# A change to a kernel

A Trainium2 kernel in raw Bass. Each change is traced through the code before it is run; then its result is given, and at the end why.

## The inputs

From the reference program:

~~~python
kernel_name = 'mk_xattn_ffn_d1_seqx_r8_9f8753'
~~~

The reference program's inputs, by name, type and shape:

~~~text
x: float32 [8, 256, 128]
ctx_512: float32 [8, 1601, 64]
L0_xattn_Wq: float32 [128, 128]
L0_xattn_bq: float32 [128]
L0_xattn_Wk: float32 [64, 128]
L0_xattn_bk: float32 [128]
L0_xattn_Wv: float32 [64, 128]
L0_xattn_bv: float32 [128]
L0_ffn_norm_weight: float32 [128]
L0_ffn_router_w: float32 [8, 128]
L0_ffn_sw1: float32 [128, 512]
L0_ffn_sb1: float32 [512]
L0_ffn_sw2: float32 [512, 128]
L0_ffn_sb2: float32 [128]
L0_ffn_ew1: float32 [8, 128, 512]
L0_ffn_eb1: float32 [8, 512]
L0_ffn_ew2: float32 [8, 512, 128]
L0_ffn_eb2: float32 [8, 128]
~~~

## The kernel

This version passes the check below. Parts that the changes do not touch are left out, as marked.

~~~python
from contextlib import ExitStack
import concourse.bass as bass
from concourse import mybir
F32 = mybir.dt.float32
F32R = mybir.dt.float32r
ALU = mybir.AluOpType
ACT = mybir.ActivationFunctionType
AX = mybir.AxisListType.X
P = 128
def wait(eng, sem, value):
    if not (isinstance(value, int) and value <= 0):
        eng.wait_ge(sem, value)
class Chain:
    def __init__(self, eng, sem):
        self.eng, self.sem, self.base, self.n = eng, sem, 0, 0
    def step(self, ins):
        ins.then_inc(self.sem, 1)
        self.n += 1
        self.eng.wait_ge(self.sem, self.base + self.n)
    def enter(self, i, per_round):
        self.first, self.per_round = self.n, per_round
        self.base = (i - 1) * per_round
    def leave(self, rounds):
        assert self.n == self.first + self.per_round, (self.n - self.first, self.per_round)
        self.base, self.n = 0, self.first + rounds * self.per_round
def xattn_moe_kernel(nc, x, ctx, Wq, bq, Wk, bk, Wv, bv, nw, router_w, sw1, sb1, sw2, sb2,
                     ew1, eb1, ew2, eb2, out):
    B, LQ, D = x.shape
    NK, KD = ctx.shape[1:]
    E, _, H = ew1.shape
    T = B * LQ
    NT = T // P
    HB = H // P
    KT = NK // P
    TAIL = NK - KT * P
    TAILE = TAIL + TAIL % 2
    NKT = KT + 1
    NE = E + 1
    CH = 512
    NC = T // CH
    BLK = NE * HB
    PAIRS = B // 2
    assert D == P and LQ == 2 * P and 2 * KD == P and T % CH == 0 and B % 2 == 0
    GROUPS = [(a, min(a + 4, NKT)) for a in range(0, NKT, 4)]
    NG = len(GROUPS)
    def tile_rows(j):
        return P if j < KT else TAIL
    xt = x.rearrange("b (s p) d -> p (b s) d", p=P)
    ot = out.rearrange("b (s p) d -> p (b s) d", p=P)
    comb_d = nc.dram_tensor("comb_scratch", (E, T), F32, kind="Internal").ap()
    with ExitStack() as st:
        def sb(name, shape, dt=F32, ctx_=None):
            return (ctx_ or st).enter_context(nc.sbuf_tensor(name, shape, dt))
        def sem(name):
            return st.enter_context(nc.semaphore(name))
# ... lines 56 to 60 left out
        ident = sb("ident", [P, P])
# ... lines 62 to 67 left out
        rwTl = sb("rwTl", [P, E], F32R)
        ph1 = ExitStack()
        craw = [sb(f"craw{u}", [P, NKT, KD], F32, ph1) for u in range(2)]
        cnat = [sb(f"cnat{u}", [P, NKT, 2 * KD], F32R, ph1) for u in range(2)]
        cT = [sb(f"cT{u}", [P, KT * P + TAILE], F32R, ph1) for u in range(2)]
        probs = [sb(f"probs{s}", [P, NK + NK % 2], F32, ph1) for s in range(2)]
        pTh = sb("pTh", [P, NKT, LQ], F32R, ph1)
        pTl = sb("pTl", [P, NKT, LQ], F32R, ph1)
        wraw = [sb(f"wraw{u}", [P, 2 * H], F32, ph1) for u in range(2)]
        xn = sb("xn", [P, 2, D], F32, ph1)
        yn = sb("yn", [P, 2, D], F32, ph1)
        xnT = sb("xnT", [P, LQ], F32, ph1)
        qh = [sb(f"qh{u}", [P, LQ], F32R, ph1) for u in range(2)]
        ql = [sb(f"ql{u}", [P, LQ], F32R, ph1) for u in range(2)]
        oT = sb("oT", [P, LQ], F32, ph1)
        st6 = sb("st6", [P, NT, 6], F32, ph1)
        st6b = sb("st6b", [P, 2, 6], F32, ph1)
        mv1 = sb("mv1", [P, NT, 2], F32, ph1)
# ... lines 86 to 96 left out
        rows = sb("rows", [BLK + 4, P], F32, ph1)
        wq_s = sb("wq_s", [P, D], F32, ph1)
        wk_s = sb("wk_s", [KD, D], F32, ph1)
        wv2 = sb("wv2", [P, D], F32, ph1)
        rw_s = sb("rw_s", [E, D], F32, ph1)
        bvB = sb("bvB", [P, D], F32, ph1)
        wqT = sb("wqT", [P, D], F32, ph1)
# ... lines 104 to 125 left out
        ps = st.enter_context(nc.psum_tensor("ps", [P, 8, 512], F32))
        S = ps[:, 0:4, :].rearrange("p a b -> p (a b)")
        PT = [ps[:, 4, :], ps[:, 5, :]]
        PV = ps[:, 6, 0:LQ]
        MI = ps[:, 7, :]
        CT = [ps[:, 6, :], ps[:, 7, :]]
        x_in0, x_in1, setup_in = sem("x_in0"), sem("x_in1"), sem("setup_in")
        ctx_in = [sem("ctx_in0"), sem("ctx_in1")]
        w_in = [sem("w_in0"), sem("w_in1")]
        consts = sem("consts")
        setT, setT_out = sem("setT"), sem("setT_out")
        setM, setM_out = sem("setM"), sem("setM_out")
        c_hi, w_hi = sem("c_hi"), sem("w_hi")
        c_split = sem("c_split")
# ... lines 140 to 142 left out
        ln1, ln2 = sem("ln1"), sem("ln2")
        cT_full, cT_out = sem("cT_full"), sem("cT_out")
        xnT_full, xnT_out = sem("xnT_full"), sem("xnT_out")
        q_full, qh_out, q_out = sem("q_full"), sem("qh_out"), sem("q_out")
        s_done = sem("s_done")
        bias_done = sem("bias_done")
        exp_done = sem("exp_done")
        pt_full, pth_out, ptl_out = sem("pt_full"), sem("pth_out"), sem("ptl_out")
        pv_done, oT_out = sem("pv_done"), sem("oT_out")
        o_done, x1_out = sem("o_done"), sem("x1_out")
        yT_full, yTh_out, yT_out = sem("yT_full"), sem("yTh_out"), sem("yT_out")
# ... lines 154 to 163 left out
        block = st.enter_context(nc.Block())
        @block.sync
        def _(sp):
            def load_ctx(b, u):
                nc.sync.dma_start(craw[u][:, 0:KT, :], ctx[b, 0:KT * P, :].rearrange("(p j) d -> p j d", j=KT)).then_inc(ctx_in[u], 16)
                nc.sync.dma_start(craw[u][0:TAIL, KT, :], ctx[b, KT * P:NK, :]).then_inc(ctx_in[u], 16)
            def load_weights(w1, w2, u):
                nc.sync.dma_start(wraw[u][:, 0:H], w1).then_inc(w_in[u], 16)
                nc.sync.dma_start(wraw[u][:, H:2 * H].rearrange("p (j o) -> p j o", j=HB),
                                  w2.rearrange("(j p) o -> p j o", p=P)).then_inc(w_in[u], 16)
            nc.sync.dma_start(xa[:, 0:4, :], xt[:, 0:4, :]).then_inc(x_in0, 16)
            nc.sync.dma_start(wq_s[:], Wq).then_inc(setup_in, 16)
            nc.sync.dma_start(wk_s[:], Wk).then_inc(setup_in, 16)
            nc.sync.dma_start(rows[0:E * HB, :], eb1.rearrange("e (j p) -> (e j) p", p=P)).then_inc(setup_in, 16)
            nc.sync.dma_start(rows[E * HB:BLK, :], sb1.rearrange("(j p) -> j p", p=P)).then_inc(setup_in, 16)
            for r, v in ((BQ, bq), (BK, bk), (NW, nw), (SB2, sb2)):
                nc.sync.dma_start(rows[r:r + 1, :], v.rearrange("(a p) -> a p", a=1)).then_inc(setup_in, 16)
            nc.sync.dma_start(rw_s[:], router_w).then_inc(setup_in, 16)
            nc.sync.dma_start(wv2[0:KD, :], Wv).then_inc(setup_in, 16)
            nc.sync.dma_start(wv2[KD:P, :], Wv).then_inc(setup_in, 16)
            nc.sync.dma_start(bvB[:], bv.partition_broadcast(P)).then_inc(setup_in, 16)
            nc.sync.dma_start(eb2s[:], eb2).then_inc(setup_in, 16)
            sp.wait_ge(consts, 1)
            load_ctx(0, 0)
            load_ctx(1, 1)
            nc.sync.dma_start(xa[:, 4:NT, :], xt[:, 4:NT, :]).then_inc(x_in1, 16)
            load_weights(sw1, sw2, 0)
            load_weights(ew1[0], ew2[0], 1)
            def batch(b, u, last):
                if not last:
                    wait(sp, c_split, b + 1)
                    load_ctx(b + 2, u)
                if not (last and u == 1):
                    wait(sp, w_split, b + 1)
                    load_weights(ew1[b + 1], ew2[b + 1], u)
            batch(0, 0, False)
            batch(1, 1, False)
            with sp.Fori(1, PAIRS - 1) as i:
                batch(2 * i, 0, False)
                batch(2 * i + 1, 1, False)
            batch(B - 2, 0, True)
            batch(B - 1, 1, True)
            sp.wait_ge(combT_out, 1)
            nc.sync.dma_start(comb_d, combT[:]).then_inc(comb_st, 16)
            sp.wait_ge(comb_st, 16)
            sp.wait_ge(w_split, NE)
            nc.sync.dma_start(cb[:, :, 0:CH], comb_d[:, 0:CH].partition_broadcast(P)).then_inc(cb_in0, 16)
            for c in range(1, NC):
                nc.sync.dma_start(cb[:, :, c * CH:(c + 1) * CH],
                                  comb_d[:, c * CH:(c + 1) * CH].partition_broadcast(P)).then_inc(cb_in1, 16)
            with sp.Fori(0, NC) as c:
                sp.wait_ge(outs_out, c + 1)
                nc.sync.dma_start(ot[:, bass.ts(c, CH // P), :], outs[:]).then_inc(out_st, 16)
            sp.wait_ge(out_st, 16 * NC)
        @block.gpsimd
        def _(pool):
# ... lines 220 to 228 left out
            ch.step(gp.memset(mhalf[:], -0.5))
            def split_ctx(b, k):
                pool.wait_ge(c_hi, b + 1)
                gp.tensor_tensor(cnat[k][:, :, KD:2 * KD], craw[k][:], cnat[k][:, :, 0:KD].bitcast(F32),
                                 ALU.subtract).then_inc(c_split, 1)
            def split_weights(n, e, u):
                pool.wait_ge(w_hi, n + 1)
                gp.tensor_tensor(Wl[:, e, :], wraw[u][:], Wh[:, e, :].bitcast(F32), ALU.subtract).then_inc(w_split, 1)
            def norm1(b):
                wait(pool, xnT_full, b)
                t = bass.ts(b, 2)
                ch.step(gp.tensor_tensor(xn[:], xa[:, t, :], mv1[:, t, 0:1].broadcast_to([P, 2, D]), ALU.subtract))
                gp.tensor_tensor(xn[:], xn[:], rstd1[:, 1, t].unsqueeze(2).broadcast_to([P, 2, D]),
                                 ALU.mult).then_inc(ln1, 1)
                gp.tensor_tensor(xa[:, t, :], xa[:, t, :],
                                 bvB[:].unsqueeze(1).broadcast_to([P, 2, D]), ALU.add).then_inc(xb_out, 1)
# ... lines 245 to 258 left out
            split_ctx(0, 0)
            pool.wait_ge(stats1, 1)
            ch.step(gp.tensor_tensor(rstd1[:, 0, :], mv1[:, :, 1], eps1[:], ALU.add))
            ch.step(gp.tensor_tensor(rstd1[:, 1, :], rstd1[:, 0, :], mhalf[:], ALU.pow))
            pool.wait_ge(setup_in, 16 * 13)
            norm1(0)
            norm1(1)
            def cycle(b, k):
                if not (isinstance(b, int) and b == B - 1):
                    split_ctx(b + 1, 1 - k)
                if not (isinstance(b, int) and b >= B - 2):
                    norm1(b + 2)
                if not (isinstance(b, int) and b < 2):
                    norm2(b - 2)
                split_weights(b, E if isinstance(b, int) and b == 0 else b - 1, k)
            cycle(0, 0)
            cycle(1, 1)
            with pool.Fori(1, PAIRS - 1) as i:
# ... lines 277 to 299 left out
        def _(act):
# ... lines 301 to 307 left out
            def ctx_groups(b, k, gs):
                for g in gs:
                    j0, j1 = GROUPS[g]
                    act.wait_ge(cT_full, NG * b + g + 1)
                    w = (j1 - j0) * P if j1 <= KT else TAILE
                    a.copy(cT[k][:, j0 * P:j0 * P + w], CT[g % 2][:, 0:w]).then_inc(cT_out, 1)
            def queriesT(b):
                act.wait_ge(xnT_full, b + 1)
                a.copy(xnT[:], MI[:, 0:LQ]).then_inc(xnT_out, 1)
            def queries(b, k):
                act.wait_ge(q_full, b + 1)
                a.activation(qh[k][:], MI[:, 0:LQ], ACT.Identity, bias=bqk[:, 0:1]).then_inc(qh_out, 1)
            def ctx_hi(b, k):
                wait(act, ctx_in[k], (b + (2 - k)) * 16)
                wait(act, pv_done, b - 1)
                a.copy(cnat[k][:, :, 0:KD], craw[k][:]).then_inc(c_hi, 1)
            def weights_hi(n, e, u):
                wait(act, w_in[u], (n + (2 - u)) * 16)
                a.copy(Wh[:, e, :], wraw[u][:]).then_inc(w_hi, 1)
            def exps(g, k, s):
                act.wait_ge(bias_done, g + 1)
                a.activation(probs[s][:, 0:1024], S[:, 0:1024], ACT.Exp, bias=nbias[s][:],
                             accum_out=rsum[k][:, s, 0:1]).then_inc(exp_done, 1)
                a.activation(probs[s][:, 1024:NK], S[:, 1024:NK], ACT.Exp, bias=nbias[s][:],
                             accum_out=rsum[k][:, s, 1:2]).then_inc(exp_done, 1)
            def prob_groups(g, s, ns):
                for n in ns:
                    j0, j1 = GROUPS[n]
                    act.wait_ge(pt_full, NG * g + n + 1)
                    r = tile_rows(j1 - 1)
                    a.copy(pTh[0:r, j0:j1, s * P:(s + 1) * P],
                           PT[n % 2][0:r, 0:(j1 - j0) * P].rearrange("p (a b) -> p a b", b=P)).then_inc(pth_out, 1)
            def attn_out(b):
                act.wait_ge(pv_done, b + 1)
                a.copy(oT[:], PV).then_inc(oT_out, 1)
            def normedT(b):
                act.wait_ge(yT_full, b + 1)
                a.activation(xTh[:, bass.ts(b, LQ)], MI[:, 0:LQ], ACT.Copy, scale=cols[:, NW:NW + 1]).then_inc(yTh_out, 1)
            ctx_hi(0, 0)
            ctx_groups(0, 0, range(NG))
            act.wait_ge(bqk_out, 1)
            for b in range(2):
                queriesT(b)
                queries(b, b)
            exps(0, 0, 0)
            def cycle(b, k):
                last = isinstance(b, int) and b == B - 1
                if not last:
                    ctx_hi(b + 1, 1 - k)
                prob_groups(2 * b, 0, (0, 1))
                if not last:
                    ctx_groups(b + 1, 1 - k, (0, 1))
                exps(2 * b + 1, k, 1)
                if not last:
                    ctx_groups(b + 1, 1 - k, (2, 3))
                prob_groups(2 * b, 0, (2, 3))
                prob_groups(2 * b + 1, 1, (0, 1))
                if not last:
                    exps(2 * b + 2, 1 - k, 0)
                more = not (isinstance(b, int) and b >= B - 2)
                prob_groups(2 * b + 1, 1, (2, 3))
                if more:
                    queriesT(b + 2)
                    queries(b + 2, k)
                weights_hi(b, E if isinstance(b, int) and b == 0 else b - 1, k)
                attn_out(b)
                if not (isinstance(b, int) and b < 2):
                    normedT(b - 2)
            cycle(0, 0)
            cycle(1, 1)
            with act.Fori(1, PAIRS - 1) as i:
                cycle(2 * i, 0)
                cycle(2 * i + 1, 1)
            cycle(B - 2, 0)
            cycle(B - 1, 1)
            weights_hi(B, B - 1, 0)
            normedT(B - 2)
            normedT(B - 1)
            act.wait_ge(lg_full, 1)
            a.activation(pr[:].rearrange("p t e -> p (t e)"), MI[:, 0:NT * E], ACT.Exp, scale=-1.0).then_inc(nexp, 1)
            act.wait_ge(combT_full, 1)
            a.copy(combT[:], S[0:E, 0:T]).then_inc(combT_out, 1)
            def relus(c):
                for m in range(BLK):
                    j = m % HB
                    act.wait_ge(up_done, BLK * c + m + 1)
                    wait(act, split_out, BLK * c + m - 1)
                    a.activation(rl[m % 2][:], ps[:, j, :], ACT.Relu, bias=cols[:, B1 + m:B1 + m + 1]).then_inc(relu_out, 1)
# ... lines 396 to 399 left out
        def _(pe):
            mm, tr = nc.tensor.matmul, nc.tensor.transpose
            pe.wait_ge(consts, 2)
            pe.wait_ge(setup_in, 16 * 13)
            tr(ps[:, 0, 0:D], wq_s[:], ident[:]).then_inc(setT, 1)
            tr(ps[:, 1, 0:KD], wk_s[:], ident[0:KD, 0:KD]).then_inc(setT, 1)
            tr(ps[:, 2, 0:BLK + 4], rows[:], ident[0:BLK + 4, 0:BLK + 4]).then_inc(setT, 1)
            tr(ps[:, 3, 0:E], rw_s[:], ident[0:E, 0:E]).then_inc(setT, 1)
            pe.wait_ge(setT_out, 6)
            mm(ps[:, 0, 0:2 * KD + 1], wqT[:], wk2T[:], start=True, stop=True).then_inc(setM, 1)
            mm(ps[:, 1, 0:1], wk2T[:, 0:2 * KD], cols[:, BQ:BQ + 1], start=True, stop=True).then_inc(setM, 1)
            mm(ps[:, 2, 0:1], bqrep[:], cols[:, BK:BK + 1], start=True, stop=True).then_inc(setM, 1)
            def ctx_groups(b, k):
                pe.wait_ge(c_split, b + 1)
                for g, (j0, j1) in enumerate(GROUPS):
                    if g == 0:
                        wait(pe, oT_out, b - 1)
                    elif g == 1 and not (isinstance(b, int) and b == 0):
                        wait(pe, q_out, b + 1)
                        wait(pe, yT_out, b - 3)
                    elif g > 1:
                        pe.wait_ge(cT_out, NG * b + g - 1)
                    for j in range(j0, j1):
                        r = P if j < KT else TAILE
                        last = tr(CT[g % 2][:, (j - j0) * P:(j - j0) * P + r],
                                  cnat[k][0:r, j, :].bitcast(F32), ident[0:r, 0:r])
                    last.then_inc(cT_full, 1)
            def queriesT(b):
                pe.wait_ge(ln1, b + 1)
                wait(pe, x1_out, b - 2)
                wait(pe, q_out, b)
                for s in range(2):
                    last = tr(MI[:, s * P:(s + 1) * P], xn[:, s, :], ident[:])
                last.then_inc(xnT_full, 1)
            def queries(b):
                pe.wait_ge(xnT_out, b + 1)
                mm(MI[:, 0:LQ], wqk[:, 0:2 * KD], xnT[:], start=True, stop=True)
                for s in range(2):
                    last = mm(MI[:, LQ + s:LQ + s + 1], xnT[:, s * P:(s + 1) * P], wqk[:, 2 * KD:2 * KD + 1],
                              start=True, stop=True)
                last.then_inc(q_full, 1)
            def scores(g, b, k, s):
                if s == 0:
                    pe.wait_ge(q_out, b + 1)
                for n, (j0, j1) in enumerate(GROUPS):
                    if n % 2 == 0:
                        wait(pe, exp_done, 2 * g - 1 + n // 2)
                    if s == 0:
                        pe.wait_ge(cT_out, NG * b + n + 1)
                    a0 = j0 * P
                    w = (j1 - j0) * P if j1 <= KT else TAILE
                    mm(S[:, a0:a0 + w], qh[k][:, s * P:(s + 1) * P], cT[k][:, a0:a0 + w], start=True, stop=False)
                    last = mm(S[:, a0:a0 + w], ql[k][:, s * P:(s + 1) * P], cT[k][:, a0:a0 + w], start=False, stop=True)
                    if n % 2 == 1:
                        last.then_inc(s_done, 1)
            def turns(g, s, ns):
                if ns[0] == 0:
                    pe.wait_ge(exp_done, 2 * g + 2)
                for n in ns:
                    j0, j1 = GROUPS[n]
                    wait(pe, ptl_out, NG * g + n - 1)
                    for j in range(j0, j1):
                        r = tile_rows(j)
                        last = tr(PT[n % 2][0:r, (j - j0) * P:(j - j0 + 1) * P],
                                  probs[s][:, j * P:j * P + r], ident[:])
                    last.then_inc(pt_full, 1)
            def attend(b, k, ns):
                for n in ns:
                    j0, j1 = GROUPS[n]
                    pe.wait_ge(ptl_out, NG * (2 * b + 1) + n + 1)
                    if n == 0:
                        wait(pe, oT_out, b)
                        pe.wait_ge(cT_out, ctx_copied(b))
                    for j in range(j0, j1):
                        r = tile_rows(j)
                        mm(PV, cnat[k][0:r, j, :], pTh[0:r, j, :], start=(j == 0), stop=False)
                        last = mm(PV, cnat[k][0:r, j, :], pTl[0:r, j, :], start=False, stop=(j == NKT - 1))
                if ns[-1] == NG - 1:
                    last.then_inc(pv_done, 1)
            def ctx_copied(b):
                return NG * B if isinstance(b, int) and b == B - 1 else NG * (b + 2)
            def project(b):
                pe.wait_ge(oT_out, b + 1)
                wait(pe, yT_out, b - 1)
                for s in range(2):
                    last = mm(MI[:, s * P:(s + 1) * P], oT[:, s * P:(s + 1) * P], wv2[:], start=True, stop=True)
                last.then_inc(o_done, 1)
            def normedT(b, queries_read, projections_read):
                pe.wait_ge(ln2, b + 1)
                pe.wait_ge(q_out, queries_read)
                pe.wait_ge(x1_out, projections_read)
                wait(pe, yT_out, b)
                for s in range(2):
                    last = tr(MI[:, s * P:(s + 1) * P], yn[:, s, :], ident[:])
                last.then_inc(yT_full, 1)
            def router(c):
                t = slice(c * CH, (c + 1) * CH)
                mm(S[0:E, t], rwTh[:], xTh[:, t], start=True, stop=False)
                mm(S[0:E, t], rwTh[:], xTl[:, t], start=False, stop=False)
                return mm(S[0:E, t], rwTl[:], xTh[:, t], start=False, stop=True)
            ctx_groups(0, 0)
            pe.wait_ge(setM_out, 1)
            pe.wait_ge(bqk_out, 1)
            pe.wait_ge(cT_out, NG)
            for b in range(2):
                queriesT(b)
                queries(b)
            scores(0, 0, 0, 0)
            def cycle(b, k):
                first = isinstance(b, int) and b == 0
                last = isinstance(b, int) and b == B - 1
                more = not (isinstance(b, int) and b >= B - 2)
                scores(2 * b + 1, b, k, 1)
                turns(2 * b, 0, (0, 1))
                if not last:
                    ctx_groups(b + 1, 1 - k)
                turns(2 * b, 0, (2, 3))
                if not last:
                    scores(2 * b + 2, b + 1, 1 - k, 0)
                turns(2 * b + 1, 1, (0, 1))
                if not first:
                    project(b - 1)
                turns(2 * b + 1, 1, (2, 3))
                if more:
                    queriesT(b + 2)
                attend(b, k, (0, 1))
                if more:
                    queries(b + 2)
                attend(b, k, (2, 3))
                if not (isinstance(b, int) and b < 2):
                    normedT(b - 2, b + 3 if more else B, b)
            cycle(0, 0)
            cycle(1, 1)
            with pe.Fori(1, PAIRS - 1) as i:
                cycle(2 * i, 0)
                cycle(2 * i + 1, 1)
            cycle(B - 2, 0)
            cycle(B - 1, 1)
            project(B - 1)
            normedT(B - 2, B, B)
            normedT(B - 1, B, B)
            pe.wait_ge(yT_out, B)
            for c in range(NC):
                last = router(c)
# ... lines 544 to 553 left out
            LAG = 3
# ... lines 555 to 608 left out
        def _(dve):
            v = nc.vector
            ch = Chain(dve, dve_chain)
            def stats2(b):
                for s in range(2):
                    last = v.bn_stats(st6b[:, s, :], xa[:, 2 * b + s, :])
                return last
            def moments2():
                for s in range(2):
                    last = v.bn_aggr(mv2[:, s, :], st6b[:, s, :])
                last.then_inc(stats2_out, 1)
# ... lines 620 to 639 left out
            def queries(b, k):
                dve.wait_ge(qh_out, b + 1)
                v.scalar_tensor_tensor(out=ql[k][:], in0=MI[:, 0:LQ], scalar=bqk[:, 0:1], in1=qh[k][:].bitcast(F32),
                                       op0=ALU.add, op1=ALU.subtract)
                v.tensor_scalar(cq[k][:], MI[:, LQ:LQ + 2], bqk[:, 1:2], None, ALU.add).then_inc(q_out, 1)
            def row_max(g, k, s):
                dve.wait_ge(s_done, 2 * g + 1)
                v.tensor_reduce(mx[:, 0:1], S[:, 0:1024], AX, ALU.max)
                dve.wait_ge(s_done, 2 * g + 2)
                ch.step(v.tensor_reduce(mx[:, 1:2], S[:, 1024:NK], AX, ALU.max))
                ch.step(v.scalar_tensor_tensor(out=mx[:, 2:3], in0=mx[:, 0:1], scalar=mx[:, 1:2],
                                               in1=cq[k][:, s:s + 1], op0=ALU.max, op1=ALU.add))
                v.scalar_tensor_tensor(out=nbias[s][:], in0=mx[:, 2:3], scalar=-1.0, in1=cq[k][:, s:s + 1],
                                       op0=ALU.mult, op1=ALU.add).then_inc(bias_done, 1)
            def prob_groups(g, s, ns):
                for n in ns:
                    j0, j1 = GROUPS[n]
                    dve.wait_ge(pth_out, NG * g + n + 1)
                    r = tile_rows(j1 - 1)
                    part = (slice(0, r), slice(j0, j1), slice(s * P, (s + 1) * P))
                    v.tensor_tensor(pTl[part], PT[n % 2][0:r, 0:(j1 - j0) * P].rearrange("p (a b) -> p a b", b=P),
                                    pTh[part].bitcast(F32), ALU.subtract).then_inc(ptl_out, 1)
            def row_sums(b, k):
                dve.wait_ge(exp_done, 4 * b + 4)
                ch.step(v.tensor_tensor(rinv[:, 0, :], rsum[k][:, :, 0], rsum[k][:, :, 1], ALU.add))
                v.reciprocal(rinv[:, 1, :], rinv[:, 0, :]).then_inc(rinv_out, 1)
            def x1(b):
                dve.wait_ge(rinv_out, b + 1)
                dve.wait_ge(xb_out, b + 1)
                dve.wait_ge(o_done, b + 1)
                for s in range(2):
                    last = v.scalar_tensor_tensor(out=xa[:, 2 * b + s, :], in0=MI[:, s * P:(s + 1) * P],
                                                  scalar=rinv[:, 1, s:s + 1], in1=xa[:, 2 * b + s, :],
                                                  op0=ALU.mult, op1=ALU.add)
                last.then_inc(x1_out, 1)
                dve.wait_ge(x1_out, b + 1)
            def normedT(b):
                dve.wait_ge(yTh_out, b + 1)
                t = bass.ts(b, LQ)
                v.scalar_tensor_tensor(out=xTl[:, t], in0=MI[:, 0:LQ], scalar=cols[:, NW:NW + 1],
                                       in1=xTh[:, t].bitcast(F32), op0=ALU.mult, op1=ALU.subtract).then_inc(yT_out, 1)
            for b in range(2):
                queries(b, b)
            row_max(0, 0, 0)
            def cycle(b, k):
                first = isinstance(b, int) and b == 0
                last = isinstance(b, int) and b == B - 1
                later = not (isinstance(b, int) and b < 2)
                if later:
                    wait(dve, ln2, b - 2)
                row_max(2 * b + 1, k, 1)
                if later:
                    moments2()
                prob_groups(2 * b, 0, (0, 1))
                prob_groups(2 * b, 0, (2, 3))
                if not last:
                    row_max(2 * b + 2, 1 - k, 0)
                prob_groups(2 * b + 1, 1, (0, 1))
                if not first:
                    x1(b - 1)
                prob_groups(2 * b + 1, 1, (2, 3))
                if not first:
                    stats2(b - 1)
                if not (isinstance(b, int) and b >= B - 2):
                    queries(b + 2, k)
                row_sums(b, k)
                if later:
                    normedT(b - 2)
            cycle(0, 0)
            cycle(1, 1)
            with dve.Fori(1, PAIRS - 1) as i:
                ch.enter(i, 2 * (4 + 1))
                cycle(2 * i, 0)
                cycle(2 * i + 1, 1)
            ch.leave(PAIRS - 2)
            cycle(B - 2, 0)
            cycle(B - 1, 1)
            dve.wait_ge(ln2, B - 2)
            moments2()
            x1(B - 1)
            ch.step(stats2(B - 1))
            normedT(B - 2)
            dve.wait_ge(ln2, B - 1)
            moments2()
            normedT(B - 1)
            dve.wait_ge(lgT_full, 1)
            v.tensor_copy(lgT[:], S[0:E, 0:T]).then_inc(lgT_out, 1)
            dve.wait_ge(nexp, 1)
# ... lines 728 to 764 left out
            def store(c):
                dve.wait_ge(finT_full, c + 1)
                wait(dve, out_st, 16 * c)
                v.tensor_tensor(outs[:], MI[:].rearrange("p (t d) -> p t d", d=D),
                                xa[:, bass.ts(c, CH // P), :], ALU.add).then_inc(outs_out, 1)
# ... lines 770 to 786 left out
_INS = ['x', 'ctx_512', 'L0_xattn_Wq', 'L0_xattn_bq', 'L0_xattn_Wk', 'L0_xattn_bk', 'L0_xattn_Wv', 'L0_xattn_bv',
        'L0_ffn_norm_weight', 'L0_ffn_router_w', 'L0_ffn_sw1', 'L0_ffn_sb1', 'L0_ffn_sw2', 'L0_ffn_sb2',
        'L0_ffn_ew1', 'L0_ffn_eb1', 'L0_ffn_ew2', 'L0_ffn_eb2']
_OUTS = [((8, 256, 128), 'float32')]
def kernel(**inputs):
# ... lines 792 to 797 left out
    for name in _INS:
        a = _np.ascontiguousarray(inputs[name])
        arrays[f"in_{name}_dram"] = a
        args.append(nc.dram_tensor(f"in_{name}_dram", a.shape, _mybir.dt.from_np(a.dtype), kind="ExternalInput").ap())
    for i, (shape, dtype) in enumerate(_OUTS):
        dt = _mybir.dt.from_np(_np.dtype(dtype))
        args.append(nc.dram_tensor(f"out_{i}_dram", shape, dt, kind="ExternalOutput").ap())
# ... lines 805 to 809 left out
~~~

## The check

Each version is built for the chip and then run in the instruction-level simulator with its race detector on. The run must end, and the outputs must be finite and agree with the reference within bounds. A version can fail by a data race, a semaphore race, a deadlock, NaN or inf, wrong values, a read of memory that it has not written, or a refusal by the build. The simulator fills memory that was never written with NaN and refuses most reads of bytes that still belong to an earlier tile. The race detector takes semaphore waits and drains, with what follows from them, as order. Queue order serves between TensorE's matmuls and transposes, except in the row-tile case below; on another engine it does not order a compute instruction's write after an earlier compute instruction's read, whatever the distance. It also counts as data races, when nothing orders them, two engines on one PSUM bank and 32-partition quadrant, reads included; two matmuls from different row tiles of one tiling mode into one bank and quadrant; and two Pool instructions in which different Q7 cores both read or both write the same 16 partitions, the cores being counted from each operand's start partition. A wait on an engine's compute instruction covers its earlier compute instructions. Most reads of SBUF or PSUM bytes last written under another tensor's name are refused, padding included.

## Change 1, to the kernel above

~~~diff
--- before.py
+++ after.py
@@ -68,18 +68,18 @@
         rwTl = sb("rwTl", [P, E], F32R)
         ph1 = ExitStack()
         craw = [sb(f"craw{u}", [P, NKT, KD], F32, ph1) for u in range(2)]
-        cnat = [sb(f"cnat{u}", [P, NKT, 2 * KD], F32R, ph1) for u in range(2)]
+        cpv = [sb(f"cpv{u}", [P, NKT, KD], F32, ph1) for u in range(2)]
+        cnat = sb("cnat", [P, NKT, 2 * KD], F32R, ph1)
         cT = [sb(f"cT{u}", [P, KT * P + TAILE], F32R, ph1) for u in range(2)]
         probs = [sb(f"probs{s}", [P, NK + NK % 2], F32, ph1) for s in range(2)]
-        pTh = sb("pTh", [P, NKT, LQ], F32R, ph1)
-        pTl = sb("pTl", [P, NKT, LQ], F32R, ph1)
+        pT = [sb(f"pT{u}", [P, NKT, LQ], F32, ph1) for u in range(2)]
         wraw = [sb(f"wraw{u}", [P, 2 * H], F32, ph1) for u in range(2)]
         xn = sb("xn", [P, 2, D], F32, ph1)
         yn = sb("yn", [P, 2, D], F32, ph1)
         xnT = sb("xnT", [P, LQ], F32, ph1)
         qh = [sb(f"qh{u}", [P, LQ], F32R, ph1) for u in range(2)]
         ql = [sb(f"ql{u}", [P, LQ], F32R, ph1) for u in range(2)]
-        oT = sb("oT", [P, LQ], F32, ph1)
+        oT = sb("oT", [KD, LQ], F32, ph1)
         st6 = sb("st6", [P, NT, 6], F32, ph1)
         st6b = sb("st6b", [P, 2, 6], F32, ph1)
         mv1 = sb("mv1", [P, NT, 2], F32, ph1)
@@ -97,7 +97,7 @@
         rows = sb("rows", [BLK + 4, P], F32, ph1)
         wq_s = sb("wq_s", [P, D], F32, ph1)
         wk_s = sb("wk_s", [KD, D], F32, ph1)
-        wv2 = sb("wv2", [P, D], F32, ph1)
+        wv_s = sb("wv_s", [KD, D], F32, ph1)
         rw_s = sb("rw_s", [E, D], F32, ph1)
         bvB = sb("bvB", [P, D], F32, ph1)
         wqT = sb("wqT", [P, D], F32, ph1)
@@ -126,11 +126,11 @@
         ps = st.enter_context(nc.psum_tensor("ps", [P, 8, 512], F32))
         S = ps[:, 0:4, :].rearrange("p a b -> p (a b)")
         PT = [ps[:, 4, :], ps[:, 5, :]]
-        PV = ps[:, 6, 0:LQ]
+        PV = ps[0:KD, 6, 0:LQ]
         MI = ps[:, 7, :]
-        CT = [ps[:, 6, :], ps[:, 7, :]]
         x_in0, x_in1, setup_in = sem("x_in0"), sem("x_in1"), sem("setup_in")
         ctx_in = [sem("ctx_in0"), sem("ctx_in1")]
+        cpv_in = [sem("cpv_in0"), sem("cpv_in1")]
         w_in = [sem("w_in0"), sem("w_in1")]
         consts = sem("consts")
         setT, setT_out = sem("setT"), sem("setT_out")
@@ -147,7 +147,8 @@
         s_done = sem("s_done")
         bias_done = sem("bias_done")
         exp_done = sem("exp_done")
-        pt_full, pth_out, ptl_out = sem("pt_full"), sem("pth_out"), sem("ptl_out")
+        pt_full = sem("pt_full")
+        pt0_out, pt1_out = sem("pt0_out"), sem("pt1_out")
         pv_done, oT_out = sem("pv_done"), sem("oT_out")
         o_done, x1_out = sem("o_done"), sem("x1_out")
         yT_full, yTh_out, yT_out = sem("yT_full"), sem("yTh_out"), sem("yT_out")
@@ -164,9 +165,9 @@
         block = st.enter_context(nc.Block())
         @block.sync
         def _(sp):
-            def load_ctx(b, u):
-                nc.sync.dma_start(craw[u][:, 0:KT, :], ctx[b, 0:KT * P, :].rearrange("(p j) d -> p j d", j=KT)).then_inc(ctx_in[u], 16)
-                nc.sync.dma_start(craw[u][0:TAIL, KT, :], ctx[b, KT * P:NK, :]).then_inc(ctx_in[u], 16)
+            def load_keys(dst, b, done):
+                nc.sync.dma_start(dst[:, 0:KT, :], ctx[b, 0:KT * P, :].rearrange("(p j) d -> p j d", j=KT)).then_inc(done, 16)
+                nc.sync.dma_start(dst[0:TAIL, KT, :], ctx[b, KT * P:NK, :]).then_inc(done, 16)
             def load_weights(w1, w2, u):
                 nc.sync.dma_start(wraw[u][:, 0:H], w1).then_inc(w_in[u], 16)
                 nc.sync.dma_start(wraw[u][:, H:2 * H].rearrange("p (j o) -> p j o", j=HB),
@@ -179,23 +180,27 @@
             for r, v in ((BQ, bq), (BK, bk), (NW, nw), (SB2, sb2)):
                 nc.sync.dma_start(rows[r:r + 1, :], v.rearrange("(a p) -> a p", a=1)).then_inc(setup_in, 16)
             nc.sync.dma_start(rw_s[:], router_w).then_inc(setup_in, 16)
-            nc.sync.dma_start(wv2[0:KD, :], Wv).then_inc(setup_in, 16)
-            nc.sync.dma_start(wv2[KD:P, :], Wv).then_inc(setup_in, 16)
+            nc.sync.dma_start(wv_s[:], Wv).then_inc(setup_in, 16)
             nc.sync.dma_start(bvB[:], bv.partition_broadcast(P)).then_inc(setup_in, 16)
             nc.sync.dma_start(eb2s[:], eb2).then_inc(setup_in, 16)
             sp.wait_ge(consts, 1)
-            load_ctx(0, 0)
-            load_ctx(1, 1)
+            load_keys(craw[0], 0, ctx_in[0])
+            load_keys(craw[1], 1, ctx_in[1])
             nc.sync.dma_start(xa[:, 4:NT, :], xt[:, 4:NT, :]).then_inc(x_in1, 16)
             load_weights(sw1, sw2, 0)
             load_weights(ew1[0], ew2[0], 1)
+            load_keys(cpv[0], 0, cpv_in[0])
+            load_keys(cpv[1], 1, cpv_in[1])
             def batch(b, u, last):
                 if not last:
                     wait(sp, c_split, b + 1)
-                    load_ctx(b + 2, u)
+                    load_keys(craw[u], b + 2, ctx_in[u])
                 if not (last and u == 1):
                     wait(sp, w_split, b + 1)
                     load_weights(ew1[b + 1], ew2[b + 1], u)
+                if not (isinstance(b, int) and (b == 0 or b == B - 1)):
+                    wait(sp, pv_done, b)
+                    load_keys(cpv[1 - u], b + 1, cpv_in[1 - u])
             batch(0, 0, False)
             batch(1, 1, False)
             with sp.Fori(1, PAIRS - 1) as i:
@@ -229,7 +234,7 @@
             ch.step(gp.memset(mhalf[:], -0.5))
             def split_ctx(b, k):
                 pool.wait_ge(c_hi, b + 1)
-                gp.tensor_tensor(cnat[k][:, :, KD:2 * KD], craw[k][:], cnat[k][:, :, 0:KD].bitcast(F32),
+                gp.tensor_tensor(cnat[:, :, KD:2 * KD], craw[k][:], cnat[:, :, 0:KD].bitcast(F32),
                                  ALU.subtract).then_inc(c_split, 1)
             def split_weights(n, e, u):
                 pool.wait_ge(w_hi, n + 1)
@@ -260,16 +265,17 @@
             pool.wait_ge(stats1, 1)
             ch.step(gp.tensor_tensor(rstd1[:, 0, :], mv1[:, :, 1], eps1[:], ALU.add))
             ch.step(gp.tensor_tensor(rstd1[:, 1, :], rstd1[:, 0, :], mhalf[:], ALU.pow))
-            pool.wait_ge(setup_in, 16 * 13)
+            pool.wait_ge(setup_in, 16 * 12)
             norm1(0)
+            split_ctx(1, 1)
             norm1(1)
             def cycle(b, k):
-                if not (isinstance(b, int) and b == B - 1):
-                    split_ctx(b + 1, 1 - k)
                 if not (isinstance(b, int) and b >= B - 2):
                     norm1(b + 2)
                 if not (isinstance(b, int) and b < 2):
                     norm2(b - 2)
+                if not (isinstance(b, int) and b >= B - 2):
+                    split_ctx(b + 2, k)
                 split_weights(b, E if isinstance(b, int) and b == 0 else b - 1, k)
             cycle(0, 0)
             cycle(1, 1)
@@ -310,7 +316,7 @@
                     j0, j1 = GROUPS[g]
                     act.wait_ge(cT_full, NG * b + g + 1)
                     w = (j1 - j0) * P if j1 <= KT else TAILE
-                    a.copy(cT[k][:, j0 * P:j0 * P + w], CT[g % 2][:, 0:w]).then_inc(cT_out, 1)
+                    a.copy(cT[k][:, j0 * P:j0 * P + w], PT[g % 2][:, 0:w]).then_inc(cT_out, 1)
             def queriesT(b):
                 act.wait_ge(xnT_full, b + 1)
                 a.copy(xnT[:], MI[:, 0:LQ]).then_inc(xnT_out, 1)
@@ -319,8 +325,8 @@
                 a.activation(qh[k][:], MI[:, 0:LQ], ACT.Identity, bias=bqk[:, 0:1]).then_inc(qh_out, 1)
             def ctx_hi(b, k):
                 wait(act, ctx_in[k], (b + (2 - k)) * 16)
-                wait(act, pv_done, b - 1)
-                a.copy(cnat[k][:, :, 0:KD], craw[k][:]).then_inc(c_hi, 1)
+                wait(act, cT_full, NG * b)
+                a.copy(cnat[:, :, 0:KD], craw[k][:]).then_inc(c_hi, 1)
             def weights_hi(n, e, u):
                 wait(act, w_in[u], (n + (2 - u)) * 16)
                 a.copy(Wh[:, e, :], wraw[u][:]).then_inc(w_hi, 1)
@@ -330,13 +336,13 @@
                              accum_out=rsum[k][:, s, 0:1]).then_inc(exp_done, 1)
                 a.activation(probs[s][:, 1024:NK], S[:, 1024:NK], ACT.Exp, bias=nbias[s][:],
                              accum_out=rsum[k][:, s, 1:2]).then_inc(exp_done, 1)
-            def prob_groups(g, s, ns):
+            def prob_groups(b, k, ns):
                 for n in ns:
                     j0, j1 = GROUPS[n]
-                    act.wait_ge(pt_full, NG * g + n + 1)
+                    act.wait_ge(pt_full, NG * (2 * b + 1) + n + 1)
                     r = tile_rows(j1 - 1)
-                    a.copy(pTh[0:r, j0:j1, s * P:(s + 1) * P],
-                           PT[n % 2][0:r, 0:(j1 - j0) * P].rearrange("p (a b) -> p a b", b=P)).then_inc(pth_out, 1)
+                    a.copy(pT[k][0:r, j0:j1, P:2 * P],
+                           PT[n % 2][0:r, 0:(j1 - j0) * P].rearrange("p (a b) -> p a b", b=P)).then_inc(pt1_out, 1)
             def attn_out(b):
                 act.wait_ge(pv_done, b + 1)
                 a.copy(oT[:], PV).then_inc(oT_out, 1)
@@ -345,34 +351,35 @@
                 a.activation(xTh[:, bass.ts(b, LQ)], MI[:, 0:LQ], ACT.Copy, scale=cols[:, NW:NW + 1]).then_inc(yTh_out, 1)
             ctx_hi(0, 0)
             ctx_groups(0, 0, range(NG))
+            ctx_hi(1, 1)
             act.wait_ge(bqk_out, 1)
-            for b in range(2):
-                queriesT(b)
-                queries(b, b)
+            queriesT(0)
+            queries(0, 0)
+            queriesT(1)
+            queries(1, 1)
             exps(0, 0, 0)
             def cycle(b, k):
+                first = isinstance(b, int) and b == 0
                 last = isinstance(b, int) and b == B - 1
-                if not last:
-                    ctx_hi(b + 1, 1 - k)
-                prob_groups(2 * b, 0, (0, 1))
+                more = not (isinstance(b, int) and b >= B - 2)
                 if not last:
                     ctx_groups(b + 1, 1 - k, (0, 1))
                 exps(2 * b + 1, k, 1)
                 if not last:
                     ctx_groups(b + 1, 1 - k, (2, 3))
-                prob_groups(2 * b, 0, (2, 3))
-                prob_groups(2 * b + 1, 1, (0, 1))
+                prob_groups(b, k, (0, 1))
                 if not last:
                     exps(2 * b + 2, 1 - k, 0)
-                more = not (isinstance(b, int) and b >= B - 2)
-                prob_groups(2 * b + 1, 1, (2, 3))
+                prob_groups(b, k, (2, 3))
                 if more:
                     queriesT(b + 2)
+                    ctx_hi(b + 2, k)
                     queries(b + 2, k)
-                weights_hi(b, E if isinstance(b, int) and b == 0 else b - 1, k)
-                attn_out(b)
+                weights_hi(b, E if first else b - 1, k)
                 if not (isinstance(b, int) and b < 2):
                     normedT(b - 2)
+                if not first:
+                    attn_out(b - 1)
             cycle(0, 0)
             cycle(1, 1)
             with act.Fori(1, PAIRS - 1) as i:
@@ -381,6 +388,7 @@
             cycle(B - 2, 0)
             cycle(B - 1, 1)
             weights_hi(B, B - 1, 0)
+            attn_out(B - 1)
             normedT(B - 2)
             normedT(B - 1)
             act.wait_ge(lg_full, 1)
@@ -400,7 +408,7 @@
         def _(pe):
             mm, tr = nc.tensor.matmul, nc.tensor.transpose
             pe.wait_ge(consts, 2)
-            pe.wait_ge(setup_in, 16 * 13)
+            pe.wait_ge(setup_in, 16 * 12)
             tr(ps[:, 0, 0:D], wq_s[:], ident[:]).then_inc(setT, 1)
             tr(ps[:, 1, 0:KD], wk_s[:], ident[0:KD, 0:KD]).then_inc(setT, 1)
             tr(ps[:, 2, 0:BLK + 4], rows[:], ident[0:BLK + 4, 0:BLK + 4]).then_inc(setT, 1)
@@ -409,24 +417,25 @@
             mm(ps[:, 0, 0:2 * KD + 1], wqT[:], wk2T[:], start=True, stop=True).then_inc(setM, 1)
             mm(ps[:, 1, 0:1], wk2T[:, 0:2 * KD], cols[:, BQ:BQ + 1], start=True, stop=True).then_inc(setM, 1)
             mm(ps[:, 2, 0:1], bqrep[:], cols[:, BK:BK + 1], start=True, stop=True).then_inc(setM, 1)
-            def ctx_groups(b, k):
-                pe.wait_ge(c_split, b + 1)
-                for g, (j0, j1) in enumerate(GROUPS):
+            def ctx_groups(b, gs):
+                for g in gs:
+                    j0, j1 = GROUPS[g]
                     if g == 0:
-                        wait(pe, oT_out, b - 1)
-                    elif g == 1 and not (isinstance(b, int) and b == 0):
-                        wait(pe, q_out, b + 1)
-                        wait(pe, yT_out, b - 3)
-                    elif g > 1:
-                        pe.wait_ge(cT_out, NG * b + g - 1)
+                        pe.wait_ge(c_split, b + 1)
+                    if isinstance(b, int) and (b == 0 or b == 1 and g < 2):
+                        wait(pe, cT_out, NG * b + g - 1)
+                    elif g < 2:
+                        pe.wait_ge(pt1_out, NG * (b - 1) - 1 + g)
+                    else:
+                        pe.wait_ge(pt0_out, NG * (b - 1) + g + 1)
                     for j in range(j0, j1):
                         r = P if j < KT else TAILE
-                        last = tr(CT[g % 2][:, (j - j0) * P:(j - j0) * P + r],
-                                  cnat[k][0:r, j, :].bitcast(F32), ident[0:r, 0:r])
+                        last = tr(PT[g % 2][:, (j - j0) * P:(j - j0) * P + r],
+                                  cnat[0:r, j, :].bitcast(F32), ident[0:r, 0:r])
                     last.then_inc(cT_full, 1)
             def queriesT(b):
                 pe.wait_ge(ln1, b + 1)
-                wait(pe, x1_out, b - 2)
+                wait(pe, x1_out, b - 3)
                 wait(pe, q_out, b)
                 for s in range(2):
                     last = tr(MI[:, s * P:(s + 1) * P], xn[:, s, :], ident[:])
@@ -452,37 +461,40 @@
                     last = mm(S[:, a0:a0 + w], ql[k][:, s * P:(s + 1) * P], cT[k][:, a0:a0 + w], start=False, stop=True)
                     if n % 2 == 1:
                         last.then_inc(s_done, 1)
-            def turns(g, s, ns):
-                if ns[0] == 0:
-                    pe.wait_ge(exp_done, 2 * g + 2)
+            def turns(b, k, s, ns):
+                mine, other = (pt0_out, pt1_out) if s == 0 else (pt1_out, pt0_out)
                 for n in ns:
                     j0, j1 = GROUPS[n]
-                    wait(pe, ptl_out, NG * g + n - 1)
+                    if n % 2 == 0:
+                        pe.wait_ge(exp_done, 2 * (2 * b + s) + n // 2 + 1)
+                    if n >= 2:
+                        pe.wait_ge(mine, NG * b + n - 1)
+                    elif not (isinstance(b, int) and b == B - 1):
+                        pe.wait_ge(cT_out, NG * (b + 1) + 2 * s + n + 1)
+                    else:
+                        pe.wait_ge(other, NG * (b + s) - 1 + n)
                     for j in range(j0, j1):
                         r = tile_rows(j)
                         last = tr(PT[n % 2][0:r, (j - j0) * P:(j - j0 + 1) * P],
                                   probs[s][:, j * P:j * P + r], ident[:])
                     last.then_inc(pt_full, 1)
-            def attend(b, k, ns):
-                for n in ns:
-                    j0, j1 = GROUPS[n]
-                    pe.wait_ge(ptl_out, NG * (2 * b + 1) + n + 1)
-                    if n == 0:
-                        wait(pe, oT_out, b)
-                        pe.wait_ge(cT_out, ctx_copied(b))
-                    for j in range(j0, j1):
-                        r = tile_rows(j)
-                        mm(PV, cnat[k][0:r, j, :], pTh[0:r, j, :], start=(j == 0), stop=False)
-                        last = mm(PV, cnat[k][0:r, j, :], pTl[0:r, j, :], start=False, stop=(j == NKT - 1))
-                if ns[-1] == NG - 1:
+            def attend(b, k, j0, j1):
+                if j0 == 0:
+                    pe.wait_ge(pt0_out, NG * (b + 1))
+                    pe.wait_ge(pt1_out, NG * (b + 1))
+                    pe.wait_ge(cpv_in[k], (b + 2 - k) * 16)
+                    wait(pe, oT_out, b)
+                for j in range(j0, j1):
+                    r = tile_rows(j)
+                    last = mm(PV, cpv[k][0:r, j, :], pT[k][0:r, j, :], start=(j == 0), stop=(j == NKT - 1))
+                if j1 == NKT:
                     last.then_inc(pv_done, 1)
-            def ctx_copied(b):
-                return NG * B if isinstance(b, int) and b == B - 1 else NG * (b + 2)
             def project(b):
                 pe.wait_ge(oT_out, b + 1)
-                wait(pe, yT_out, b - 1)
+                wait(pe, yT_out, b)
+                pe.wait_ge(q_out, min(b + 4, B) if isinstance(b, int) else b + 4)
                 for s in range(2):
-                    last = mm(MI[:, s * P:(s + 1) * P], oT[:, s * P:(s + 1) * P], wv2[:], start=True, stop=True)
+                    last = mm(MI[:, s * P:(s + 1) * P], oT[:, s * P:(s + 1) * P], wv_s[:], start=True, stop=True)
                 last.then_inc(o_done, 1)
             def normedT(b, queries_read, projections_read):
                 pe.wait_ge(ln2, b + 1)
@@ -497,37 +509,48 @@
                 mm(S[0:E, t], rwTh[:], xTh[:, t], start=True, stop=False)
                 mm(S[0:E, t], rwTh[:], xTl[:, t], start=False, stop=False)
                 return mm(S[0:E, t], rwTl[:], xTh[:, t], start=False, stop=True)
-            ctx_groups(0, 0)
+            ctx_groups(0, range(NG))
             pe.wait_ge(setM_out, 1)
             pe.wait_ge(bqk_out, 1)
-            pe.wait_ge(cT_out, NG)
             for b in range(2):
                 queriesT(b)
                 queries(b)
-            scores(0, 0, 0, 0)
+                if b == 0:
+                    scores(0, 0, 0, 0)
             def cycle(b, k):
                 first = isinstance(b, int) and b == 0
                 last = isinstance(b, int) and b == B - 1
                 more = not (isinstance(b, int) and b >= B - 2)
+                def attend_before(j0, j1):
+                    if not first:
+                        attend(b - 1, 1 - k, j0, j1)
                 scores(2 * b + 1, b, k, 1)
-                turns(2 * b, 0, (0, 1))
                 if not last:
-                    ctx_groups(b + 1, 1 - k)
-                turns(2 * b, 0, (2, 3))
+                    ctx_groups(b + 1, (0, 1))
+                attend_before(0, 3)
+                turns(b, k, 0, (0, 1))
+                attend_before(3, 4)
+                turns(b, k, 0, (2, 3))
+                attend_before(4, 5)
+                if not last:
+                    ctx_groups(b + 1, (2, 3))
+                attend_before(5, 7)
                 if not last:
                     scores(2 * b + 2, b + 1, 1 - k, 0)
-                turns(2 * b + 1, 1, (0, 1))
-                if not first:
-                    project(b - 1)
-                turns(2 * b + 1, 1, (2, 3))
+                turns(b, k, 1, (0, 1))
+                attend_before(7, 9)
                 if more:
                     queriesT(b + 2)
-                attend(b, k, (0, 1))
+                turns(b, k, 1, (2, 3))
+                attend_before(9, 10)
                 if more:
                     queries(b + 2)
-                attend(b, k, (2, 3))
+                attend_before(10, 11)
                 if not (isinstance(b, int) and b < 2):
-                    normedT(b - 2, b + 3 if more else B, b)
+                    normedT(b - 2, b + 3 if more else B, b - 1)
+                if not first:
+                    attend_before(11, NKT)
+                    project(b - 1)
             cycle(0, 0)
             cycle(1, 1)
             with pe.Fori(1, PAIRS - 1) as i:
@@ -535,8 +558,9 @@
                 cycle(2 * i + 1, 1)
             cycle(B - 2, 0)
             cycle(B - 1, 1)
+            attend(B - 1, 1, 0, NKT)
+            normedT(B - 2, B, B - 1)
             project(B - 1)
-            normedT(B - 2, B, B)
             normedT(B - 1, B, B)
             pe.wait_ge(yT_out, B)
             for c in range(NC):
@@ -651,14 +675,13 @@
                                                in1=cq[k][:, s:s + 1], op0=ALU.max, op1=ALU.add))
                 v.scalar_tensor_tensor(out=nbias[s][:], in0=mx[:, 2:3], scalar=-1.0, in1=cq[k][:, s:s + 1],
                                        op0=ALU.mult, op1=ALU.add).then_inc(bias_done, 1)
-            def prob_groups(g, s, ns):
+            def prob_groups(b, k, ns):
                 for n in ns:
                     j0, j1 = GROUPS[n]
-                    dve.wait_ge(pth_out, NG * g + n + 1)
+                    dve.wait_ge(pt_full, NG * 2 * b + n + 1)
                     r = tile_rows(j1 - 1)
-                    part = (slice(0, r), slice(j0, j1), slice(s * P, (s + 1) * P))
-                    v.tensor_tensor(pTl[part], PT[n % 2][0:r, 0:(j1 - j0) * P].rearrange("p (a b) -> p a b", b=P),
-                                    pTh[part].bitcast(F32), ALU.subtract).then_inc(ptl_out, 1)
+                    v.tensor_copy(pT[k][0:r, j0:j1, 0:P],
+                                  PT[n % 2][0:r, 0:(j1 - j0) * P].rearrange("p (a b) -> p a b", b=P)).then_inc(pt0_out, 1)
             def row_sums(b, k):
                 dve.wait_ge(exp_done, 4 * b + 4)
                 ch.step(v.tensor_tensor(rinv[:, 0, :], rsum[k][:, :, 0], rsum[k][:, :, 1], ALU.add))
@@ -678,50 +701,46 @@
                 t = bass.ts(b, LQ)
                 v.scalar_tensor_tensor(out=xTl[:, t], in0=MI[:, 0:LQ], scalar=cols[:, NW:NW + 1],
                                        in1=xTh[:, t].bitcast(F32), op0=ALU.mult, op1=ALU.subtract).then_inc(yT_out, 1)
-            for b in range(2):
-                queries(b, b)
+            queries(0, 0)
             row_max(0, 0, 0)
+            queries(1, 1)
             def cycle(b, k):
-                first = isinstance(b, int) and b == 0
-                last = isinstance(b, int) and b == B - 1
                 later = not (isinstance(b, int) and b < 2)
-                if later:
-                    wait(dve, ln2, b - 2)
                 row_max(2 * b + 1, k, 1)
                 if later:
+                    x1(b - 2)
+                if not (isinstance(b, int) and b == 0):
+                    row_sums(b - 1, 1 - k)
+                if later:
+                    ch.step(stats2(b - 2))
+                    wait(dve, ln2, b - 2)
+                prob_groups(b, k, (0,))
+                if later:
                     moments2()
-                prob_groups(2 * b, 0, (0, 1))
-                prob_groups(2 * b, 0, (2, 3))
-                if not last:
+                prob_groups(b, k, (1, 2, 3))
+                if not (isinstance(b, int) and b == B - 1):
                     row_max(2 * b + 2, 1 - k, 0)
-                prob_groups(2 * b + 1, 1, (0, 1))
-                if not first:
-                    x1(b - 1)
-                prob_groups(2 * b + 1, 1, (2, 3))
-                if not first:
-                    stats2(b - 1)
                 if not (isinstance(b, int) and b >= B - 2):
                     queries(b + 2, k)
-                row_sums(b, k)
                 if later:
                     normedT(b - 2)
             cycle(0, 0)
             cycle(1, 1)
             with dve.Fori(1, PAIRS - 1) as i:
-                ch.enter(i, 2 * (4 + 1))
+                ch.enter(i, 2 * (4 + 2))
                 cycle(2 * i, 0)
                 cycle(2 * i + 1, 1)
             ch.leave(PAIRS - 2)
             cycle(B - 2, 0)
             cycle(B - 1, 1)
-            dve.wait_ge(ln2, B - 2)
-            moments2()
-            x1(B - 1)
-            ch.step(stats2(B - 1))
-            normedT(B - 2)
-            dve.wait_ge(ln2, B - 1)
-            moments2()
-            normedT(B - 1)
+            for b in (B - 2, B - 1):
+                x1(b)
+                if b == B - 2:
+                    row_sums(B - 1, 1)
+                ch.step(stats2(b))
+                dve.wait_ge(ln2, b)
+                moments2()
+                normedT(b)
             dve.wait_ge(lgT_full, 1)
             v.tensor_copy(lgT[:], S[0:E, 0:T]).then_inc(lgT_out, 1)
             dve.wait_ge(nexp, 1)
~~~

### Trace

1. Diff, in order.
- Buffers: `cnat` becomes one buffer; `cpv[2]` (F32) is new; `pTh/pTl` become `pT[2]` (F32); `oT` and `wv_s` have KD partitions.
- PSUM: `PV` is `ps[0:KD, 6, 0:LQ]`. `CT` is gone, so context transposes share `PT` (banks 4, 5).
- Semaphores: `cpv_in`, `pt0_out` and `pt1_out` replace `pth_out/ptl_out`; `setup_in` goes to 16*12.
- SP: `load_keys`, with `cpv` reloaded behind `pv_done`.
- Pool: `split_ctx` moves to b+2.
- ACT: `ctx_hi` waits on `cT_full`; `prob_groups` handles only s=1; `attn_out` is one batch late.
- PE: new waits in `ctx_groups`, `turns`, `attend`, `project`; `attend(b-1)` is spread over cycle b.
- DVE: copies s=0; `x1`, `stats2`, `row_sums` are moved; the chain count is 4+2.

2. Shapes. `w = ... else TAILE` with NG=4 means NKT=13, KT=12, groups (0,4),(4,8),(8,12),(12,13). B=8. The attend pieces 0,3,4,5,7,9,10,11,13 cover every j once. Space: two `cnat` at 6656 B become one plus two `cpv` at 3328 B; `pT` equals `pTh`+`pTl`; growth is zero.

3. Operands. `mm(PV, cpv[k][0:r, j, :], pT[k][0:r, j, :])` is F32 by F32, K=r, M=64, N=256: one bank, matching `PV`. `project` has K=64 from `oT` and `wv_s`, M=N=128, legal. Is an unwritten row read in the tail? `load_keys` writes rows 0:TAIL, `pT` is written 0:r with r=TAIL, and reads use 0:r. Scores still use `cnat` with TAILE rows from `craw`, whose source of the pad row is unchanged.

4. `setup_in`: wq, wk, eb1, sb1, four rows, rw, wv, bvB, eb2 make 12. It matches.

5. `cpv`. The initial loads give 32 each. `attend(b,k)` waits (b+2-k)*16: b=0 32, b=1 32, b=2 64, b=7 128. Loads into `cpv[1]` are 1,3,5,7, so 128. `batch(b)` for b=1..6 loads b+1 after `pv_done` >= b, which is attend(b-1), the previous reader of that slot. b=7 is skipped. The count increments of two loads never mix, since each reload follows an attend that saw the full count.

6. Single `cnat`. Can ACT overwrite it under PE? `ctx_hi(b)` waits `cT_full` >= 4b, so the transposes of b-1 are complete, and they waited `c_split` >= b, so Pool's read is complete too. b=1: `cT_full` 4. Pool writes the low half after `c_hi`. `craw[u]` is reloaded after `c_split`.

7. Banks 4, 5. PE's order in cycle b is ctx 0,1; turns s0 0..3; ctx 2,3; turns s1 0..3.
- ctx(b+1) g0/g1 wait `pt1_out` 4b-1/4b: s1 groups 2/3 of b-1 were copied. For batch 1 they wait `cT_out` 3/4, the preceding users.
- s0 n=0/1 wait `cT_out` 4(b+1)+1/2; n=2/3 wait `pt0_out` 4b+1/2.
- ctx g2/g3 wait `pt0_out` 4b+3/4.
- s1 n=0/1 wait `cT_out` 4(b+1)+3/4; n=2/3 wait `pt1_out` 4b+1/2.
- b=7: s0 waits `pt1_out` 27/28 and s1 waits `pt0_out` 31/32, exactly the preceding readers.
Each bank's previous reader is finished before PE writes, and each reader waits on PE.

8. `probs`. Does `exps(2b+2)` overwrite `probs[0]` early? ACT no longer copies s=0, but `prob_groups(b,k,(0,1))` waits `pt_full` >= 8b+5 first, past all four s0 turns. `exps(2b+1)` follows `pt_full` 8b from the prior cycle. The turns wait `exp_done` 4b+1, 4b+2, 4b+3, 4b+4 for the halves they read.

9. `pT[k]`. Written in cycle b, read by attend(b) in cycle b+1 after `pt0_out` and `pt1_out` reach 4(b+1). The next write, in cycle b+2, waits on a turn PE issues after that attend, and TensorE completes in order.

10. Bank 6 and `oT`. `attend(b)` waits `oT_out` >= b before its start matmul. `attn_out(b)` waits `pv_done` b+1, which follows `project(b-1)` on PE, so `oT` is free. Interleaved transposes touch other banks, so the PV accumulation bits survive.

11. Bank 7. Cycle b: queriesT(b+2) waits `x1_out` b-1 and `q_out` b+2; project(b-2) was the last user and x1(b-2) gives b-1. normedT(b-2) waits `q_out` b+3 and `x1_out` b-1. project(b-1) waits `yT_out` b-1 and `q_out` b+3. Cycle 1: project(0) waits `q_out` 4, from queries(3). Cycles 6, 7: `q_out` 8. Tail: normedT(6) waits x1 7, project(7) waits `yT_out` 7, normedT(7) waits x1 8. The removed `cT_out` NG wait guarded CT in bank 7, now unused by it.

12. DVE. `row_sums(b-1)` runs after x1(b-2), whose closing wait on `x1_out` frees `rinv`. x1(b-1) waits `rinv_out` b. Could `exps(2b+2)` overwrite `rsum[1-k]` first? It waits `bias_done` 2b+3, from row_max(2b+2), later than row_sums(b-1) on DVE. `st6b` is rewritten only after x1's wait covers the earlier `moments2`; `mv2` waits `ln2` b-2. `cq[k]` is rewritten by queries(b+2) after the chain steps of row_max(2b+2). Startup: row_max(0) follows `s_done`, which follows `q_out` 1. Chain per cycle: 2+2 for row_max, 1 stats2, 1 row_sums, so 6; two cycles make 12 = 2*(4+2).

13. Does anything wait in a ring? Startup: ACT ctx_hi(1) needs `cT_full` 4; Pool split_ctx(1) follows it; Pool norm1(1) needs `xnT_full` 1, which needs only norm1(0), already issued. Cycle b: PE ctx(b+1) needs split_ctx(b+1) from Pool cycle b-1. ACT ctx_hi(b+2) needs SP batch(b), behind `pv_done` b-1 (PE cycle b-1) and `w_split` b. Its `cT_full` 4(b+2) comes mid-cycle. DVE x1(b-2) needs `o_done` b-1 from PE cycle b-1. ACT normedT(b-2) precedes attn_out(b-1), and PE issues them in the same order. In the tail ACT takes attn_out(7) then normedT(6); PE attend(7) then normedT(6), then project(7). DVE finishes x1(6), moments, normedT(6), then x1(7). No ring shows. The interior of `norm2` is left out; its `ln2` increments are taken as unchanged.

14. `cT`, `qh`, `xnT`: each ACT rewrite waits on a PE increment issued after the last reader. S: scores waits `exp_done` 2g-1+n//2 as before.

15. Weighing. No fault is found. The riskiest access is the shared use of banks 4 and 5 by two readers; the `cT_out`, `pt0_out` and `pt1_out` waits in `ctx_groups` and `turns` close it. Values should hold, since full F32 replaces the hi/lo pairs. The forecast is a pass, with residual risk in the unprinted parts.

Verdict before the run: it passes the check (chance of passing: 90 in 100).

### Result

The version passed the check.

## Why change 1 passed

A near version failed with a data race:

~~~text
PsumBankConflict: PSUM bank conflict (core 0): PE WRITE(ps) and the earlier DVE READ(ps) both use PSUM bank 7, partitions 0-31, and nothing orders them: the earlier instruction is DVE instruction #78 and engine PE is only synchronized with DVE instructions through #76.
Prior Instruction I-2893 : DVE TensorScalarPtr out=[dt.float32@cq1_set:[[2, 128], [1, 2]]] in=[dt.float32@ps_set+3840:[[4096, 128], [1, 2]], dt.float32@bqk_set+1:[[2, 128], [1, 1]]] op0=AluOpType.add reverse0=False op1=AluOpType.bypass reverse1=False apply_transpose=False is_tensor_scalar_addr=False is_scalar_tensor_tensor=False is_tensor_tensor_scan=False negate_second_output=False  update:S[q_out]++1
[cut]
~~~

From that version to this one:

~~~diff
--- before.py
+++ after.py
@@ -492,6 +492,6 @@
             def project(b):
                 pe.wait_ge(oT_out, b + 1)
-                wait(pe, yT_out, b - 1)
-                wait(pe, q_out, min(b + 3, B) if isinstance(b, int) else b + 3)
+                wait(pe, yT_out, b)
+                pe.wait_ge(q_out, min(b + 4, B) if isinstance(b, int) else b + 4)
                 for s in range(2):
                     last = mm(MI[:, s * P:(s + 1) * P], oT[:, s * P:(s + 1) * P], wv_s[:], start=True, stop=True)
~~~

The easiest place to break was PSUM bank 7 (`MI`), which queries, projections and `normedT` share. Change 1 moves `project(b - 1)` from before `queriesT(b + 2)` to the end of cycle b. DVE may then still be reading `MI` in `queries(b + 2, k)` and `normedT(b - 2)`. In terms of `project(b)`, those reads finish at `q_out` b+4 and `yT_out` b, which are the two counts this version waits for.

The near version waited for b+3 and b-1. From cycle 2 on, the preceding PE `normedT` waits for `q_out` b+3 in cycle numbering, which hides the short query wait. Cycle 1 has no `normedT`. There `project(0)` waited for 3, while `queries(3)` raises 4. The message names exactly such a reader: the DVE write of `cq1` that reads `ps` and updates `q_out`, #78, with PE synchronized only through #76. The pair is likely `project(0)` against `queries(3, 1)`, since the PE instruction is cut.

The short `yT_out` wait was a second gap from cycle 2 on. In the cycles `oT_out` follows ACT's part of `normedT` but not DVE's read; no printed message shows this pair.

The deciding rule comes from the check and the message: two engines on one bank and quadrant must be ordered, reads included. The Trainium skill's PSUM page describes the same hazard on trn2.

The trace in hindsight. The forecast was right. Step 11 decided it: it recounts bank 7 and gives "project(0) waits `q_out` 4, from queries(3)", the very wait the near version lacked, and `yT_out` b-1 for `project(b-1)`. Step 15 ranks banks 4 and 5 as riskiest; their counts in step 7 recount correctly, but the near run broke in bank 7.

Step 13 is false in "which needs only norm1(0)". `xnT_full` 1 comes from PE's `queriesT(0)`, which also stands behind `ctx_groups(0, range(NG))`, `setM_out` 1 and `bqk_out` 1. No ring follows in the printed code.

Step 3's pad row and step 13's `ln2` rest on left-out lines. The pass settles both for the simulator.

To carry over. When a PE write to a shared PSUM bank moves later in a software-pipelined loop, recount its waits against every reader it now follows, especially in early cycles where a neighbouring call that carries the same wait is skipped.
